# A change to a kernel

A Trainium2 kernel in raw Bass. Each change is traced through the code before it is run; then its result is given, and at the end why.

## The inputs

From the reference program:

~~~python
kernel_name = 'mk_adj_ffn_d1_adj_r2_c61a5a'
~~~

The reference program's inputs, by name, type and shape:

~~~text
x: float32 [8, 1024, 128]
adj: int32 [8, 1024, 1024]
L0_gnn_W: float32 [128, 128]
L0_gnn_a: float32 [1, 256]
L0_ffn_Wr: float32 [128, 8]
L0_ffn_br: float32 [8]
L0_ffn_W1: float32 [8, 128, 128]
L0_ffn_b1: float32 [8, 128]
L0_ffn_g1: float32 [8, 128]
L0_ffn_be1: float32 [8, 128]
L0_ffn_m1: float32 [8, 128]
L0_ffn_v1: float32 [8, 128]
L0_ffn_W2: float32 [8, 128, 128]
L0_ffn_b2: float32 [8, 128]
L0_ffn_g2: float32 [8, 128]
L0_ffn_be2: float32 [8, 128]
L0_ffn_m2: float32 [8, 128]
L0_ffn_v2: float32 [8, 128]
L0_ffn_Wo: float32 [8, 128, 128]
L0_ffn_bo: float32 [8, 128]
~~~

## The kernel

This version passes the check below.

~~~python
from contextlib import ExitStack
import concourse.bass as bass
from concourse import mybir
P = 128
F32 = mybir.dt.float32
F32R = mybir.dt.float32r
BF16 = mybir.dt.bfloat16
I32 = mybir.dt.int32
ALU = mybir.AluOpType
ACT = mybir.ActivationFunctionType
AX_X = mybir.AxisListType.X
LN_EPS = 1e-5
BN_EPS = 1e-3
SLOPE = 0.2
MASKED = 1e30
DVE_SHARE, ACT_SHARE, POOL_SHARE = range(0, 4), range(4, 6), range(6, 8)
LAG = 3
def gat_moe(nc, x, adj, gnn_W, gnn_a, Wr, br, W1, b1, g1, be1, m1, v1, W2, b2, g2, be2, m2, v2, Wo, bo, out):
    B, N, D = x.shape
    E, _, H = W1.shape
    U = N // P
    NT = N // P
    assert B == 8 and U == 8 and E == 8 and D == P and H == P
    TOK = B * P
    HALF = TOK // 2
    x_tiles = x.rearrange("b (t p) d -> b p t d", p=P)
    out_groups = out.rearrange("b (t p) d -> t p b d", p=P)
    ctx = ExitStack()
    with ctx:
        def sb(name, shape, dt=F32):
            return ctx.enter_context(nc.sbuf_tensor(name, shape, dt))
        def sem(name):
            return ctx.enter_context(nc.semaphore(name))
        ident = sb("ident", [P, P])
        big = sb("big", [P, 1])
        minus_half = sb("minus_half", [P, 2 * E])
        neg_r = sb("neg_r", [P, B, N])
        neg_r02 = sb("neg_r02", [P, B, N])
        neg_l08 = sb("neg_l08", [P, B * U])
        h_all = sb("h_all", [P, B, NT, D])
        adj_t = sb("adj_t", [P, 2, N], I32)
        x_t = sb("x_t", [P, 4, D])
        mask = sb("mask", [P, 2, N], BF16)
        score = sb("score", [P, N])
        probs = sb("probs", [P, N])
        probsT = sb("probsT", [P, NT, P])
        row_min = sb("row_min", [P, 2])
        row_sum = sb("row_sum", [P, 2])
        row_rcp = sb("row_rcp", [P, 2])
        x1 = sb("x1", [P, 3 * TOK])
        stats = sb("stats", [P, 6])
        pro_stats = sb("pro_stats", [P, NT, 6])
        pro_mv = sb("pro_mv", [P, 2, NT, 2])
        pro_var = sb("pro_var", [P, 2, NT])
        pro_rstd = sb("pro_rstd", [P, NT])
        pro_shift = sb("pro_shift", [P, NT])
        mean_var = sb("mean_var", [P, B, 2])
        var_eps = sb("var_eps", [P, B])
        rstd = sb("rstd", [P, B])
        xn_y = sb("xn_y", [P, TOK])
        xT_hi = sb("xT_hi", [P, TOK], F32R)
        xT_lo = sb("xT_lo", [P, TOK], F32R)
        hidden = sb("hidden", [P, 2, TOK])
        a1, a2 = hidden[:, 0], hidden[:, 1]
        a1_hi = sb("a1_hi", [P, TOK], F32R)
        a1_lo = sb("a1_lo", [P, TOK], F32R)
        a2_hi = sb("a2_hi", [P, TOK], F32R)
        a2_lo = sb("a2_lo", [P, TOK], F32R)
        route_b = sb("route_b", [P, E, P])
        W1_hi = sb("W1_hi", [P, E * H], F32R)
        W1_lo = sb("W1_lo", [P, E * H], F32R)
        W2_hi = sb("W2_hi", [P, E * H], F32R)
        W2_lo = sb("W2_lo", [P, E * H], F32R)
        Wo_hi = sb("Wo_hi", [P, E * D], F32R)
        Wo_lo = sb("Wo_lo", [P, E * D], F32R)
        Wr_sb = sb("Wr_sb", [P, E])
        node_sum = sb("node_sum", [P, TOK // 2])
        meanT = sb("meanT", [P, P])
        br_b = sb("br_b", [P, E])
        prm_rows = sb("prm_rows", [P, P])
        prm = sb("prm", [P, 10 * E])
        bn_s = sb("bn_s", [P, 2 * E])
        bn_t = sb("bn_t", [P, 2 * E])
        neg_t2 = sb("neg_t2", [P, E])
        t2_diag = sb("t2_diag", [P, E * E])
        bo_sb = sb("bo_sb", [E, D])
        y_const = sb("y_const", [E, D])
        W_sb = sb("W_sb", [P, D])
        a_cols = sb("a_cols", [P, 2])
        W_aug = sb("W_aug", [P, D + 2])
        neg_r_col = sb("neg_r_col", [P, NT])
        logits = sb("logits", [P, E])
        logit_max = sb("logit_max", [P, 1])
        logit_off = sb("logit_off", [P, E])
        route_e = sb("route_e", [P, E])
        route_sum = sb("route_sum", [P, 1])
        route_rcp = sb("route_rcp", [P, 1])
        route = sb("route", [P, E])
        routeT = sb("routeT", [E, P])
        yc_T = sb("yc_T", [P, P])
        pro_x = hidden
        pro_xn = xn_y
        pro_xnT = x1[:, TOK:2 * TOK]
        s2_b = xn_y[:]
        W1_raw = x1[:, 2 * TOK:3 * TOK]
        Wo_raw = h_all[:, B - 1]
        W2_raw = route_b[:].rearrange("p e h -> p (e h)")
        bank = ctx.enter_context(nc.psum_tensor("bank", [P, 8, 512], F32))
        za = bank[:, 0:2, :].rearrange("p a n -> p (a n)")
        zb = bank[:, 2:4, :].rearrange("p a n -> p (a n)")
        yb = bank[:, 4:6, :].rearrange("p a n -> p (a n)")
        ptb = bank[:, 6, :]
        ob = bank[:, 7, :]
        pro_h = bank[:, 2:6, :].rearrange("p a (c n) -> p (a c) n", c=2)
        adj_loaded = [sem(f"adj_loaded{i}") for i in range(2)]
        xt_loaded = [sem(f"xt_loaded{i}") for i in range(4)]
        prox_loaded = [sem(f"prox_loaded{i}") for i in range(2)]
        gnn_loaded = sem("gnn_loaded")
        prm_loaded = sem("prm_loaded")
        w_loaded = sem("w_loaded")
        stored = sem("stored")
        consts = sem("consts")
        ident_ready = sem("ident_ready")
        rows_clear = sem("rows_clear")
        WT_psum = sem("WT_psum")
        WT_ready = sem("WT_ready")
        wl_psum = sem("wl_psum")
        wl_ready = sem("wl_ready")
        prm_psum = sem("prm_psum")
        prm_ready = sem("prm_ready")
        bn_step = sem("bn_step")
        s2_psum = sem("s2_psum")
        s2_ready = sem("s2_ready")
        W1_hi_ready = sem("W1_hi_ready")
        W2_scaled = sem("W2_scaled")
        W2_hi_ready = sem("W2_hi_ready")
        Wo_hi_ready = sem("Wo_hi_ready")
        W1_lo_ready = sem("W1_lo_ready")
        W2_lo_ready = sem("W2_lo_ready")
        Wo_lo_ready = sem("Wo_lo_ready")
        yc_psum = sem("yc_psum")
        yc_ready = sem("yc_ready")
        pst = sem("pst")
        pag = sem("pag")
        pve = sem("pve")
        prs = sem("prs")
        psh = sem("psh")
        pxn = sem("pxn")
        pT = sem("pT")
        pTc = sem("pTc")
        ph = sem("ph")
        phc = sem("phc")
        pl = sem("pl")
        pr = sem("pr")
        prc = sem("prc")
        pr02 = sem("pr02")
        mask_ready = sem("mask_ready")
        e_ready = sem("e_ready")
        score_ready = sem("score_ready")
        p_ready = sem("p_ready")
        rcp_ready = sem("rcp_ready")
        pt_psum = sem("pt_psum")
        pt_copied = sem("pt_copied")
        o_ready = sem("o_ready")
        x1_ready = sem("x1_ready")
        stats_ready = sem("stats_ready")
        mv_ready = sem("mv_ready")
        var_ready = sem("var_ready")
        rstd_ready = sem("rstd_ready")
        xn_ready = sem("xn_ready")
        xT_psum = sem("xT_psum")
        xhi_ready = sem("xhi_ready")
        xlo_ready = sem("xlo_ready")
        sum_step = sem("sum_step")
        meanT_psum = sem("meanT_psum")
        meanT_ready = sem("meanT_ready")
        lg_psum = sem("lg_psum")
        lg_ready = sem("lg_ready")
        lmax_ready = sem("lmax_ready")
        loff_ready = sem("loff_ready")
        re_ready = sem("re_ready")
        rr_ready = sem("rr_ready")
        route_ready = sem("route_ready")
        rb_psum = sem("rb_psum")
        rb_ready = sem("rb_ready")
        rT_psum = sem("rT_psum")
        rT_ready = sem("rT_ready")
        yc2_psum = sem("yc2_psum")
        yc2_ready = sem("yc2_ready")
        y_ready = sem("y_ready")
        yT_psum = sem("yT_psum")
        out_ready = sem("out_ready")
        z1_ready = sem("z1_ready")
        a1_ready = sem("a1_ready")
        hi1_ready = sem("hi1_ready")
        lo1_ready = sem("lo1_ready")
        z2_ready = sem("z2_ready")
        a2_ready = sem("a2_ready")
        hi2_ready = sem("hi2_ready")
        lo2_ready = sem("lo2_ready")
        z3_done = sem("z3_done")
        def runs(first, last, v):
            return not isinstance(v, int) or first <= v <= last
        def turn(u, s, lag):
            return (u - 1, s - lag) if s >= lag else (u - 2, s - lag + E)
        def early(u, s):
            return isinstance(u, int) and u == 1 and s < LAG
        def ending(u, s):
            return isinstance(u, int) and (u > U or (u == U and s >= LAG - 1))
        def side(u, s):
            return bank[:, 6:8, :].rearrange("p a n -> p (a n)") if ending(u, s) else za
        def score_of(u, s):
            return a2 if early(u, s) and s % 2 == 0 else score[:]
        def await_turns(eng, semaphore, value):
            if not isinstance(value, int) or value > 0:
                eng.wait_ge(semaphore, value)
        def over_groups(eng, body, last):
            body(1)
            with eng.Fori(2, U) as u:
                body(u)
            for u in range(U, last + 1):
                body(u)
        block = ctx.enter_context(nc.Block())
        @block.sync
        def _(sp):
            def load_tile(u, s, wait):
                n = 8 * u + s
                if wait:
                    sp.wait_ge(mask_ready, n - 1)
                sp.dma_start(adj_t[:, s % 2, :], adj[s, bass.ds(u * P, P), :]).then_inc(adj_loaded[s % 2], 16)
                if not isinstance(n, int) or n >= 4:
                    sp.wait_ge(x1_ready, n - 3)
                sp.dma_start(x_t[:, s % 4, :], x[s, bass.ds(u * P, P), :]).then_inc(xt_loaded[s % 4], 16)
            def load_batch(b):
                if b >= 2:
                    sp.wait_ge(pxn, 3 * b - 3)
                sp.dma_start(pro_x[:, b % 2, :].rearrange("p (t d) -> p t d", d=D), x_tiles[b]).then_inc(
                    prox_loaded[b % 2], 16)
            load_batch(0)
            sp.sem_inc(stored, 16)
            sp.dma_start(W_sb[:], gnn_W).then_inc(gnn_loaded, 16)
            sp.dma_start(a_cols[:], gnn_a.rearrange("o (c p) -> p (o c)", c=2), allow_slow_non_contiguous=True).then_inc(gnn_loaded, 16)
            load_batch(1)
            for s in range(2):
                load_tile(0, s, False)
            sp.wait_ge(rows_clear, 1)
            for i, v in enumerate((v1, v2, g1, g2, b1, b2, m1, m2, be1, be2)):
                sp.dma_start(prm_rows[i * E:(i + 1) * E, :], v).then_inc(prm_loaded, 16)
            sp.dma_start(W1_raw.rearrange("p (e h) -> p e h", e=E), W1.rearrange("e d h -> d e h")).then_inc(w_loaded, 16)
            sp.dma_start(route_b[:], W2.rearrange("e d h -> d e h")).then_inc(w_loaded, 16)
            sp.dma_start(Wo_raw, Wo.rearrange("e h d -> h e d")).then_inc(w_loaded, 16)
            sp.dma_start(Wr_sb[:], Wr).then_inc(w_loaded, 16)
            sp.dma_start(br_b[:], br.partition_broadcast(P)).then_inc(w_loaded, 16)
            sp.dma_start(bo_sb[:], bo).then_inc(w_loaded, 16)
            load_batch(2)
            for b in range(2, B):
                if b + 1 < B:
                    load_batch(b + 1)
                load_tile(0, b, True)
            def store(g):
                sp.wait_ge(out_ready, g + 1)
                slot = x1[:, bass.ds((g % 3) * TOK, TOK)].rearrange("p (b d) -> p b d", b=B)
                sp.dma_start(out_groups[g] if isinstance(g, int) else
                             out_groups[bass.ds(g, 1)].rearrange("t p b d -> (t p) b d"), slot).then_inc(stored, 16)
            for s in range(8):
                load_tile(1, s, True)
            with sp.Fori(2, U) as u:
                for s in range(8):
                    load_tile(u, s, True)
                store(u - 2)
            store(U - 2)
            store(U - 1)
            sp.wait_ge(stored, 16 * (U + 1))
        @block.gpsimd
        def _(pool):
            nc.gpsimd.memset(ident[:], 0.0).then_inc(consts, 1)
            nc.gpsimd.memset(big[:], MASKED).then_inc(consts, 1)
            nc.gpsimd.memset(minus_half[:], -0.5).then_inc(consts, 1)
            nc.gpsimd.memset(prm_rows[:], 0.0).then_inc(rows_clear, 1)
            nc.gpsimd.memset(t2_diag[:], 0.0).then_inc(consts, 1)
            pool.wait_ge(consts, 4)
            nc.gpsimd.affine_select(out=ident[:], in_=ident[:], compare_op=ALU.not_equal, fill=1.0, base=0,
                                    pattern=[[-1, P]], channel_multiplier=1).then_inc(ident_ready, 1)
            tt = nc.gpsimd.tensor_tensor
            def score_table(b):
                pool.wait_ge(prc, b + 1)
                nc.gpsimd.tensor_scalar(neg_r02[:, b], neg_r[:, b], SLOPE, 1.0, ALU.mult, ALU.mult).then_inc(pr02, 1)
            def batch_rstd(b):
                pool.wait_ge(pve, b + 1)
                if b >= 1:
                    pool.wait_ge(pxn, 3 * b)
                tt(pro_rstd[:], pro_var[:, b % 2], minus_half[:, 0:NT], ALU.pow).then_inc(prs, 1)
                pool.wait_ge(prs, b + 1)
                if b >= 1:
                    pool.wait_ge(pT, 2 * b)
                for t in POOL_SHARE:
                    last = nc.gpsimd.tensor_scalar(pro_xn[:, t * D:(t + 1) * D], pro_x[:, b % 2, t * D:(t + 1) * D],
                                                   pro_mv[:, b % 2, t, 0:1], pro_rstd[:, t:t + 1], ALU.subtract, ALU.mult)
                last.then_inc(pxn, 1)
            batch_rstd(0)
            batch_rstd(1)
            score_table(0)
            batch_rstd(2)
            pair = [prm[:, 2 * E * i:2 * E * (i + 1)] for i in range(5)]
            pool.wait_ge(prm_ready, 1)
            nc.gpsimd.tensor_scalar(bn_t[:], pair[0], BN_EPS, None, ALU.add).then_inc(bn_step, 1)
            pool.wait_ge(bn_step, 1)
            tt(bn_s[:], bn_t[:], minus_half[:], ALU.pow).then_inc(bn_step, 1)
            for b in range(3, B):
                score_table(b - 2)
                batch_rstd(b)
                if b == 3:
                    pool.wait_ge(bn_step, 2)
                    tt(bn_s[:], bn_s[:], pair[1], ALU.mult).then_inc(bn_step, 1)
                    tt(bn_t[:], pair[2], pair[3], ALU.subtract).then_inc(bn_step, 1)
                    pool.wait_ge(bn_step, 4)
                    tt(bn_t[:], bn_t[:], bn_s[:], ALU.mult).then_inc(bn_step, 1)
                    pool.wait_ge(bn_step, 5)
                    tt(bn_t[:], bn_t[:], pair[4], ALU.add).then_inc(bn_step, 1)
                    pool.wait_ge(bn_step, 6)
                    nc.gpsimd.tensor_scalar(neg_t2[:], bn_t[:, E:2 * E], -1.0, None, ALU.mult).then_inc(bn_step, 1)
                    nc.gpsimd.tensor_copy(t2_diag[:, 0:E * E:E + 1], bn_t[:, E:2 * E]).then_inc(bn_step, 1)
                if b == 5:
                    pool.wait_ge(Wo_hi_ready, 1)
                    tt(Wo_lo[:], Wo_raw.rearrange("p e d -> p (e d)"), Wo_hi[:].bitcast(F32), ALU.subtract).then_inc(Wo_lo_ready, 1)
            score_table(B - 2)
            score_table(B - 1)
            def group_rstd(g):
                pool.wait_ge(var_ready, g + 1)
                await_turns(pool, xn_ready, g)
                nc.gpsimd.tensor_tensor(rstd[:], var_eps[:], minus_half[:, 0:B], ALU.pow).then_inc(rstd_ready, 1)
            def group_sum(g):
                pool.wait_ge(xn_ready, g + 1)
                await_turns(pool, meanT_psum, g)
                tt(node_sum[:], xn_y[:, 0:TOK // 2], xn_y[:, TOK // 2:TOK], ALU.add).then_inc(sum_step, 1)
                pool.wait_ge(sum_step, 3 * g + 1)
                tt(node_sum[:, 0:TOK // 4], node_sum[:, 0:TOK // 4], node_sum[:, TOK // 4:TOK // 2], ALU.add).then_inc(sum_step, 1)
                pool.wait_ge(sum_step, 3 * g + 2)
                tt(node_sum[:, 0:P], node_sum[:, 0:P], node_sum[:, P:2 * P], ALU.add).then_inc(sum_step, 1)
            def iteration(u):
                for s in range(8):
                    if isinstance(u, int) and u == 1 and s == 0:
                        pool.wait_ge(s2_ready, 1)
                        tt(W2_raw, W2_raw, s2_b, ALU.mult).then_inc(W2_scaled, 1)
                        pool.wait_ge(W1_hi_ready, 1)
                        tt(W1_lo[:], W1_raw, W1_hi[:].bitcast(F32), ALU.subtract).then_inc(W1_lo_ready, 1)
                    if s == 1 and runs(0, U - 1, u - 1):
                        group_rstd(u - 1)
                    if isinstance(u, int) and u == 1 and s == 1:
                        pool.wait_ge(W2_hi_ready, 1)
                        tt(W2_lo[:], W2_raw, W2_hi[:].bitcast(F32), ALU.subtract).then_inc(W2_lo_ready, 1)
                    if s == 2 and runs(0, U - 1, u - 1):
                        group_sum(u - 1)
                    ge, e = turn(u, s, LAG + 1)
                    if runs(0, U - 1, ge) and not (isinstance(u, int) and u >= U):
                        pool.wait_ge(hi2_ready, E * ge + e + 1)
                        tt(a2_lo[:], a2, a2_hi[:].bitcast(F32), ALU.subtract).then_inc(lo2_ready, 1)
            over_groups(pool, iteration, U + 1)
        @block.scalar
        def _(act):
            def relu1(u, s):
                g, e = turn(u, s, LAG)
                if not runs(0, U - 1, g):
                    return
                k = E * g + e
                act.wait_ge(z1_ready, k + 1)
                await_turns(act, lo1_ready, k)
                nc.scalar.activation(a1, za, ACT.Relu, bias=bn_t[:, e:e + 1], scale=bn_s[:, e:e + 1]).then_inc(a1_ready, 1)
            def hi1(u, s):
                g, e = turn(u, s, LAG)
                if not runs(0, U - 1, g):
                    return
                k = E * g + e
                act.wait_ge(a1_ready, k + 1)
                await_turns(act, z2_ready, k)
                nc.scalar.activation(a1_hi[:], a1, ACT.Copy).then_inc(hi1_ready, 1)
            def hi2(u, s):
                g, e = turn(u, s, LAG + 1)
                if not runs(0, U - 1, g):
                    return
                k = E * g + e
                act.wait_ge(a2_ready, k + 1)
                await_turns(act, z3_done, k)
                nc.scalar.activation(a2_hi[:], a2, ACT.Copy).then_inc(hi2_ready, 1)
            def copy_pT(u, s, half):
                b = (s - 1) % 8
                m = 8 * u + s - 1
                if not runs(0, 8 * U - 1, m):
                    return
                act.wait_ge(pt_psum, 2 * m + half + 1)
                if half == 0:
                    await_turns(act, o_ready, m)
                nc.scalar.activation(probsT[:, 4 * half:4 * half + 4].rearrange("p t i -> p (t i)"), ptb, ACT.Copy).then_inc(pt_copied, 1)
            def add_edges(u, s):
                if not runs(0, U - 1, u):
                    return
                n = 8 * u + s
                act.wait_ge(adj_loaded[s % 2], 16 * (4 * u + s // 2 + 1))
                await_turns(act, score_ready, n - 1)
                nc.scalar.activation(mask[:, s % 2], adj_t[:, s % 2, :], ACT.Relu, bias=big[:, 0:1], scale=-MASKED).then_inc(mask_ready, 1)
            def exponentials(u, s):
                if not runs(0, U - 1, u):
                    return
                n = 8 * u + s
                act.wait_ge(score_ready, n + 1)
                await_turns(act, pt_psum, 2 * n)
                nc.scalar.activation(probs[:], score_of(u, s), ACT.Exp, bias=row_min[:, s % 2:s % 2 + 1], scale=-1.0,
                                     accum_out=row_sum[:, s % 2:s % 2 + 1]).then_inc(p_ready, 1)
            def step(u, s):
                    n = 8 * u + s
                    g = u - 1
                    if s == LAG + 1 and runs(0, U - 1, g):
                        act.wait_ge(rb_psum, g + 1)
                        await_turns(act, a2_ready, 8 * g)
                        nc.scalar.activation(route_b[:].rearrange("p e f -> p (e f)"), zb, ACT.Copy).then_inc(rb_ready, 1)
                    if early(u, s):
                        add_edges(u, s)
                    copy_pT(u, s, 0)
                    if early(u, s):
                        copy_pT(u, s, 1)
                    else:
                        add_edges(u, s)
                    relu1(u, s)
                    if s == LAG and runs(0, U - 1, g):
                        act.wait_ge(meanT_psum, g + 1)
                        nc.scalar.activation(meanT[:], ob[:, 0:P], ACT.Copy).then_inc(meanT_ready, 1)
                    if not early(u, s):
                        copy_pT(u, s, 1)
                    hi1(u, s)
                    if s == LAG - 1 and runs(0, U - 1, g):
                        act.wait_ge(xT_psum, g + 1)
                        nc.scalar.activation(xT_hi[:], side(u, s), ACT.Copy).then_inc(xhi_ready, 1)
                    if s == LAG and runs(0, U - 1, g):
                        act.wait_ge(loff_ready, g + 1)
                        nc.scalar.activation(route_e[:], logit_off[:], ACT.Exp, accum_out=route_sum[:]).then_inc(re_ready, 1)
                    exponentials(u, s)
                    hi2(u, s)
            def batch_normalise(b):
                act.wait_ge(psh, b + 1)
                if b >= 1:
                    act.wait_ge(pT, 2 * b)
                for t in ACT_SHARE:
                    last = nc.scalar.activation(pro_xn[:, t * D:(t + 1) * D], pro_x[:, b % 2, t * D:(t + 1) * D], ACT.Identity,
                                                bias=pro_shift[:, t:t + 1], scale=pro_rstd[:, t:t + 1])
                last.then_inc(pxn, 1)
            batch_normalise(0)
            for b in range(B + 1):
                for i in range(2 if b < B else 0):
                    act.wait_ge(pT, 2 * b + i + 1)
                    if b >= 1 and i == 0:
                        act.wait_ge(ph, b)
                    half = slice(i * HALF, (i + 1) * HALF)
                    nc.scalar.activation(pro_xnT[:, half], za[:, half], ACT.Copy).then_inc(pTc, 1)
                if b == B:
                    act.wait_ge(s2_psum, 1)
                    nc.scalar.activation(s2_b, za, ACT.Copy).then_inc(s2_ready, 1)
                if b >= 1:
                    copy_pT(0, b - 1, 0)
                    if b == 1:
                        act.wait_ge(consts, 4)
                    add_edges(0, b - 1)
                if b + 1 < B:
                    batch_normalise(b + 1)
                if b >= 1:
                    copy_pT(0, b - 1, 1)
                if b < B:
                    act.wait_ge(pl, 2 * b + 2)
                    if b == B - 1:
                        act.wait_ge(Wo_lo_ready, 1)
                    nc.scalar.activation(h_all[:, b], pro_h[:, :, 0:D], ACT.Copy).then_inc(phc, 1)
                if b == 5:
                    act.wait_ge(yc_psum, 1)
                    nc.scalar.activation(y_const[:], bank[0:E, 0, 0:D], ACT.Copy).then_inc(yc_ready, 1)
                if b < B:
                    act.wait_ge(pr, b + 1)
                    nc.scalar.activation(neg_r[:, b], za, ACT.Copy).then_inc(prc, 1)
                if b >= 1:
                    exponentials(0, b - 1)
                if b == 0:
                    act.wait_ge(prm_psum, 1)
                    nc.scalar.activation(prm[:], bank[:, 6, 0:10 * E], ACT.Copy).then_inc(prm_ready, 1)
                    act.wait_ge(w_loaded, 16 * 6)
                    nc.scalar.activation(Wo_hi[:], Wo_raw.rearrange("p e d -> p (e d)"), ACT.Copy).then_inc(Wo_hi_ready, 1)
                if b == 1:
                    nc.scalar.activation(W1_hi[:], W1_raw, ACT.Copy).then_inc(W1_hi_ready, 1)
            def iteration(u):
                for s in range(8):
                    if u is not None and not (isinstance(u, int) and u > U and s > 5):
                        step(u, s)
                    if isinstance(u, int) and u == 1 and s == 1:
                        act.wait_ge(W2_scaled, 1)
                        nc.scalar.activation(W2_hi[:], W2_raw, ACT.Copy).then_inc(W2_hi_ready, 1)
            over_groups(act, iteration, U + 1)
        @block.vector
        def _(dve):
            v = nc.vector
            dve.wait_ge(WT_psum, 1)
            v.tensor_copy(W_aug[:, 0:D], bank[:, 6, 0:D]).then_inc(WT_ready, 1)
            dve.wait_ge(wl_psum, 1)
            v.tensor_copy(W_aug[:, D:D + 2], bank[:, 0, 0:2]).then_inc(wl_ready, 1)
            def batch(b):
                return pro_x[:, b % 2, :].rearrange("p (t d) -> p t d", d=D)
            def batch_stats(b):
                dve.wait_ge(prox_loaded[b % 2], 16 * (b // 2 + 1))
                for t in range(NT):
                    last = v.bn_stats(pro_stats[:, t, :], batch(b)[:, t, :])
                last.then_inc(pst, 1)
                dve.wait_ge(pst, b + 1)
                if b >= 2:
                    dve.wait_ge(pxn, 3 * b - 3)
                for t in range(NT):
                    last = v.bn_aggr(pro_mv[:, b % 2, t, :], pro_stats[:, t, :])
                last.then_inc(pag, 1)
                dve.wait_ge(pag, b + 1)
                v.tensor_scalar(pro_var[:, b % 2], pro_mv[:, b % 2, :, 1], LN_EPS, None, ALU.add).then_inc(pve, 1)
            def batch_shift(b):
                dve.wait_ge(prs, b + 1)
                if b >= 1:
                    dve.wait_ge(pxn, 3 * b)
                v.scalar_tensor_tensor(pro_shift[:], pro_mv[:, b % 2, :, 0], -1.0, pro_rstd[:], ALU.mult, ALU.mult).then_inc(psh, 1)
            def batch_normalise(b):
                if b >= 1:
                    dve.wait_ge(pT, 2 * b)
                for t in DVE_SHARE:
                    last = v.tensor_scalar(pro_xn[:, t * D:(t + 1) * D], pro_x[:, b % 2, t * D:(t + 1) * D],
                                           pro_mv[:, b % 2, t, 0:1], pro_rstd[:, t:t + 1], ALU.subtract, ALU.mult)
                last.then_inc(pxn, 1)
            def batch_scores(b):
                dve.wait_ge(ph, b + 1)
                v.tensor_scalar(neg_r_col[:], pro_h[:, :, D + 1], -1.0, None, ALU.mult).then_inc(pl, 1)
                v.tensor_scalar(neg_l08[:, b * U:(b + 1) * U], pro_h[:, :, D], -(1.0 - SLOPE), None, ALU.mult).then_inc(pl, 1)
            def x1_tile(um, b):
                return x1[:, bass.ds((um % 3) * TOK + b * D, D)]
            def gate2(u, s):
                ge, e = turn(u, s, LAG + 1)
                if not runs(0, U - 1, ge):
                    return
                k = E * ge + e
                dve.wait_ge(z2_ready, k + 1)
                await_turns(dve, lo2_ready, k)
                if e == 0:
                    dve.wait_ge(rb_ready, ge + 1)
                v.scalar_tensor_tensor(a2.rearrange("p (b f) -> p b f", b=B),
                                       zb.rearrange("p (b f) -> p b f", b=B), neg_t2[:, e:e + 1],
                                       route_b[:, e:e + 1, :].to_broadcast([P, B, P]),
                                       ALU.max, ALU.mult).then_inc(a2_ready, 1)
            def scores(u, s):
                await_turns(dve, p_ready, 8 * u + s - early(u, s))
                v.scalar_tensor_tensor(score_of(u, s), neg_r[:, s], neg_l08[:, bass.ds(s * U + u, 1)], neg_r02[:, s],
                                       ALU.add, ALU.min).then_inc(e_ready, 1)
            def older(u, s):
                return (u, s - 2, 8 * u + s - 2) if s >= 2 else (u - 1, s + 6, 8 * u + s - 2)
            def residual(u, s):
                um, b, m = older(u, s)
                if not runs(0, 8 * U - 1, m):
                    return
                dve.wait_ge(o_ready, m + 1)
                dve.wait_ge(rcp_ready, m + 1)
                dve.wait_ge(xt_loaded[b % 4], 16 * (2 * um + b // 4 + 1))
                if b == 0 and runs(3, U - 1, um):
                    dve.wait_ge(stored, 16 * (um - 1))
                v.scalar_tensor_tensor(x1_tile(um, b), ob[:, 0:D], row_rcp[:, s % 2:s % 2 + 1], x_t[:, b % 4, :],
                                       ALU.mult, ALU.add).then_inc(x1_ready, 1)
            def await_residual(u, s):
                um, b, m = older(u, s)
                if not runs(0, 8 * U - 1, m):
                    return
                dve.wait_ge(x1_ready, m + 1)
                await_turns(dve, mv_ready, m)
                if b == 0:
                    await_turns(dve, xn_ready, um)
            def bn_stats(u, s):
                um, b, m = older(u, s)
                if runs(0, 8 * U - 1, m):
                    v.bn_stats(stats[:], x1_tile(um, b)).then_inc(stats_ready, 1)
                    dve.wait_ge(stats_ready, m + 1)
            def bn_aggr(u, s):
                um, b, m = older(u, s)
                if runs(0, 8 * U - 1, m):
                    v.bn_aggr(mean_var[:, b, :], stats[:]).then_inc(mv_ready, 1)
            def await_mask(u, s):
                if runs(0, U - 1, u):
                    dve.wait_ge(e_ready, 8 * u + s + 1)
                    dve.wait_ge(mask_ready, 8 * u + s + 1)
            def reciprocal(u, s):
                m = 8 * u + s - 1
                if runs(0, 8 * U - 1, m):
                    dve.wait_ge(p_ready, m + 1)
                    v.reciprocal(row_rcp[:, 1 - s % 2:2 - s % 2], row_sum[:, 1 - s % 2:2 - s % 2]).then_inc(rcp_ready, 1)
            def mask_scores(u, s):
                if runs(0, U - 1, u):
                    v.tensor_tensor_reduce(score_of(u, s), score_of(u, s), mask[:, s % 2], 1.0, 3e38, ALU.add, ALU.min,
                                           row_min[:, s % 2:s % 2 + 1]).then_inc(score_ready, 1)
            def variance(g):
                if runs(0, U - 1, g):
                    dve.wait_ge(mv_ready, 8 * g + 8)
                    v.tensor_scalar(var_eps[:], mean_var[:, :, 1], LN_EPS, None, ALU.add).then_inc(var_ready, 1)
            def normalise(g):
                if runs(0, U - 1, g):
                    dve.wait_ge(rstd_ready, g + 1)
                    for b in range(B):
                        last = v.tensor_scalar(xn_y[:, b * D:(b + 1) * D], x1_tile(g, b), mean_var[:, b, 0:1],
                                               rstd[:, b:b + 1], ALU.subtract, ALU.mult)
                    last.then_inc(xn_ready, 1)
            def tokens_lo(u, s, g):
                if runs(0, U - 1, g):
                    dve.wait_ge(xhi_ready, g + 1)
                    v.tensor_tensor(xT_lo[:], side(u, s), xT_hi[:].bitcast(F32), ALU.subtract).then_inc(xlo_ready, 1)
            def router_logits(u, s, g):
                if runs(0, U - 1, g):
                    dve.wait_ge(lg_psum, g + 1)
                    await_turns(dve, loff_ready, g)
                    v.scalar_tensor_tensor(logits[:], side(u, s)[:, 0:E], 1.0 / B, br_b[:], ALU.mult, ALU.add).then_inc(lg_ready, 1)
                    dve.wait_ge(lg_ready, g + 1)
                    v.reduce_max(logit_max[:], logits[:], AX_X).then_inc(lmax_ready, 1)
                    dve.wait_ge(lmax_ready, g + 1)
                    v.tensor_scalar(logit_off[:], logits[:], logit_max[:], None, ALU.subtract).then_inc(loff_ready, 1)
            def routing(g):
                if runs(0, U - 1, g):
                    dve.wait_ge(re_ready, g + 1)
                    await_turns(dve, route_ready, g)
                    v.reciprocal(route_rcp[:], route_sum[:]).then_inc(rr_ready, 1)
                    dve.wait_ge(rr_ready, g + 1)
                    v.tensor_scalar(route[:], route_e[:], route_rcp[:], None, ALU.mult).then_inc(route_ready, 1)
            def output(u, s, g):
                if runs(0, U - 1, g):
                    dve.wait_ge(yT_psum, g + 1)
                    slot = x1[:, bass.ds((g % 3) * TOK, TOK)]
                    v.tensor_tensor(slot, slot, side(u, s), ALU.add).then_inc(out_ready, 1)
            def split1(u, s):
                g, e = turn(u, s, LAG)
                if runs(0, U - 1, g):
                    dve.wait_ge(hi1_ready, E * g + e + 1)
                    v.tensor_tensor(a1_lo[:], a1, a1_hi[:].bitcast(F32), ALU.subtract).then_inc(lo1_ready, 1)
            def split2(u, s):
                g, e = turn(u, s, LAG + 1)
                if isinstance(u, int) and u >= U and runs(0, U - 1, g):
                    dve.wait_ge(hi2_ready, E * g + e + 1)
                    v.tensor_tensor(a2_lo[:], a2, a2_hi[:].bitcast(F32), ALU.subtract).then_inc(lo2_ready, 1)
            def route_transposed(u, s, g):
                if runs(0, U - 1, g):
                    dve.wait_ge(rT_psum, g + 1)
                    v.tensor_copy(routeT[:], side(u, s)[0:E, 0:P]).then_inc(rT_ready, 1)
            def constants(u, s, g):
                if runs(0, U - 1, g):
                    dve.wait_ge(yc2_psum, g + 1)
                    await_turns(dve, y_ready, g)
                    v.tensor_copy(yc_T[:], side(u, s)[:, 0:P]).then_inc(yc2_ready, 1)
            def mixture(g):
                if runs(0, U - 1, g):
                    dve.wait_ge(z3_done, 8 * g + 8)
                    dve.wait_ge(yc2_ready, g + 1)
                    v.tensor_tensor(xn_y[:].rearrange("p (b f) -> p b f", b=B), yb.rearrange("p (b f) -> p b f", b=B),
                                    yc_T[:].unsqueeze(1).to_broadcast([P, B, P]), ALU.add).then_inc(y_ready, 1)
            def early_step(u, s):
                if s == 1:
                    residual(u, s)
                    await_residual(u, s)
                    bn_stats(u, s)
                    bn_aggr(u, s)
                    variance(u - 1)
                    scores(u, s)
                else:
                    scores(u, s)
                    residual(u, s)
                    await_residual(u, s)
                    bn_stats(u, s)
                    bn_aggr(u, s)
                await_mask(u, s)
                reciprocal(u, s)
                if s == LAG - 1:
                    tokens_lo(u, s, u - 1)
                mask_scores(u, s)
                if s == 1:
                    normalise(u - 1)
            def step(u, s, columns=None):
                if early(u, s):
                    early_step(u, s)
                    return
                g = u - 1
                residual(u, s)
                await_residual(u, s)
                if runs(0, U - 1, u):
                    scores(u, s)
                if columns:
                    if s + 2 < B:
                        batch_shift(s + 2)
                    columns(s + 1)
                bn_stats(u, s)
                await_mask(u, s)
                reciprocal(u, s)
                bn_aggr(u, s)
                mask_scores(u, s)
                if s == 1:
                    variance(g)
                if s == LAG:
                    router_logits(u, s, g)
                gate2(u, s)
                if s == LAG:
                    routing(g)
                if s == LAG - 1:
                    tokens_lo(u, s, g)
                if s == LAG + 2:
                    output(u, s, u - 2)
                split1(u, s)
                if s == LAG + 3:
                    route_transposed(u, s, g)
                if s == LAG + 4:
                    constants(u, s, g)
                if s == LAG + 1:
                    mixture(u - 2)
                if s == LAG - 2:
                    normalise(g)
                split2(u, s)
            batch_stats(0)
            batch_shift(0)
            batch_normalise(0)
            for b in range(B + 1):
                if b + 1 < B:
                    batch_stats(b + 1)
                if b >= 1:
                    dve.wait_ge(pr02, b)
                    step(0, b - 1, batch_scores if b < B else None)
                else:
                    batch_shift(1)
                    batch_scores(0)
                if b + 1 < B:
                    batch_normalise(b + 1)
            dve.wait_ge(pxn, 3 * B)
            def iteration(u):
                for s in range(8):
                    if not (isinstance(u, int) and u > U and s > 5):
                        step(u, s)
            over_groups(dve, iteration, U + 1)
        @block.tensor
        def _(pe):
            mm = nc.tensor.matmul
            pe.wait_ge(ident_ready, 1)
            pe.wait_ge(gnn_loaded, 32)
            nc.tensor.transpose(bank[:, 6, 0:D], W_sb[:], ident[:]).then_inc(WT_psum, 1)
            mm(bank[:, 0, 0:2], W_sb[:], a_cols[:], start=True, stop=True).then_inc(wl_psum, 1)
            def three(z, w_hi, w_lo, a_hi, a_lo, await_lo, clear=True, close=True):
                for w, a, first, final in ((w_hi, a_hi, clear, False), (w_lo, a_hi, False, False), (w_hi, a_lo, False, close)):
                    if a is a_lo:
                        await_lo()
                    for i in range(2):
                        last = mm(z[:, i * HALF:(i + 1) * HALF], w, a[:, i * HALF:(i + 1) * HALF], start=first, stop=final)
                return last
            def transpose_group(z, src, done):
                for b in range(B):
                    last = nc.tensor.transpose(z[:, b * P:(b + 1) * P], src[:, b * P:(b + 1) * P], ident[:])
                last.then_inc(done, 1)
            def layer1(u, s):
                g, e = turn(u, s, LAG)
                if not runs(0, U - 1, g):
                    return None
                k = E * g + e
                if e == 0:
                    pe.wait_ge(xhi_ready if ending(u, s) else xlo_ready, g + 1)
                if ending(u, s):
                    pass
                elif s == LAG + 1 and runs(0, U - 1, u - 1):
                    pe.wait_ge(lg_ready, u)
                elif s == LAG + 3 and runs(0, U - 1, u - 2):
                    pe.wait_ge(out_ready, u - 1)
                elif s == LAG + 4 and runs(0, U - 1, u - 1):
                    pe.wait_ge(rT_ready, u)
                elif s == 0 and runs(0, U - 1, u - 2):
                    pe.wait_ge(yc2_ready, u - 1)
                await_turns(pe, a1_ready, k)
                w = slice(e * H, (e + 1) * H)
                def await_lo():
                    if e == 0:
                        pe.wait_ge(xlo_ready, g + 1)
                three(za, W1_hi[:, w], W1_lo[:, w], xT_hi, xT_lo, await_lo).then_inc(z1_ready, 1)
                return k
            def transpose_probs(u, s, half):
                m = 8 * u + s - 1
                if not runs(0, 8 * U - 1, m):
                    return
                if half == 0:
                    pe.wait_ge(p_ready, m + 1)
                await_turns(pe, pt_copied, 2 * m + half)
                for t in range(4):
                    q = 4 * half + t
                    last = nc.tensor.transpose(ptb[:, t * P:(t + 1) * P], probs[:, q * P:(q + 1) * P], ident[:])
                last.then_inc(pt_psum, 1)
            def layer3(u, s):
                g, e = turn(u, s, LAG + 2)
                if not runs(0, U - 1, g):
                    return
                k = E * g + e
                pe.wait_ge(hi2_ready, k + 1)
                if e == 0:
                    await_turns(pe, y_ready, g)
                w = slice(e * D, (e + 1) * D)
                three(yb, Wo_hi[:, w], Wo_lo[:, w], a2_hi, a2_lo, lambda: pe.wait_ge(lo2_ready, k + 1),
                      e == 0, e == E - 1).then_inc(z3_done, 1)
            def layer2(u, s):
                g, e = turn(u, s, LAG + 1)
                if not runs(0, U - 1, g):
                    return
                k = E * g + e
                pe.wait_ge(hi1_ready, k + 1)
                await_turns(pe, a2_ready, k)
                if e == 0:
                    pe.wait_ge(rb_ready, g + 1)
                w = slice(e * H, (e + 1) * H)
                three(zb, W2_hi[:, w], W2_lo[:, w], a1_hi, a1_lo, lambda: pe.wait_ge(lo1_ready, k + 1)).then_inc(z2_ready, 1)
            def attend(u, s, halves=(0, 1)):
                m = 8 * u + s - 1
                b = (s - 1) % 8
                if not runs(0, 8 * U - 1, m):
                    return
                g = u - 1
                for i in halves:
                    if i == 0:
                        await_turns(pe, x1_ready, m)
                        if s == LAG and runs(0, U - 1, g):
                            pe.wait_ge(meanT_ready, g + 1)
                    pe.wait_ge(pt_copied, 2 * m + i + 1)
                    for t in range(4 * i, 4 * i + 4):
                        last = mm(ob[:, 0:D], probsT[:, t, :], h_all[:, b, t, :], start=(t == 0), stop=(t == NT - 1))
                    if i == 1:
                        last.then_inc(o_ready, 1)
            def step(u, s):
                    g = u - 1
                    mine = runs(0, U - 1, g)
                    first = isinstance(u, int) and u == 1 and s == LAG
                    if not first:
                        transpose_probs(u, s, 0)
                    k1 = layer1(u, s)
                    if first:
                        transpose_probs(u, s, 0)
                    if s == LAG and mine:
                        pe.wait_ge(sum_step, 3 * g + 3)
                        await_turns(pe, x1_ready, 8 * u + s - 1 if runs(0, 8 * U, 8 * u + s - 1) else 8 * U)
                        nc.tensor.transpose(ob[:, 0:P], node_sum[:, 0:P], ident[:]).then_inc(meanT_psum, 1)
                    layer2(u, s)
                    transpose_probs(u, s, 1)
                    z = side(u, s)
                    if s >= LAG - 1 and s != LAG + 1 and k1 is not None and not ending(u, s):
                        pe.wait_ge(a1_ready, k1 + 1)
                    if s == LAG - 1 and mine:
                        pe.wait_ge(xn_ready, g + 1)
                        transpose_group(z, xn_y, xT_psum)
                    if s == LAG and mine:
                        pe.wait_ge(meanT_ready, g + 1)
                        mm(z[:, 0:E], meanT[:], Wr_sb[:], start=True, stop=True).then_inc(lg_psum, 1)
                    if s == LAG + 2 and runs(0, U - 1, u - 2):
                        pe.wait_ge(y_ready, u - 1)
                        if ending(u, s):
                            pe.wait_ge(lg_ready, min(u, U))
                            await_turns(pe, yc2_ready, u - 1)
                        transpose_group(z, xn_y, yT_psum)
                    if s == LAG + 3 and mine:
                        if ending(u, s):
                            pe.wait_ge(out_ready, u - 1)
                        mm(z[0:E, 0:P], route[:], ident[:], start=True, stop=True).then_inc(rT_psum, 1)
                    if s == LAG + 4 and mine:
                        pe.wait_ge(rT_ready, g + 1)
                        mm(z[:, 0:P], y_const[:], routeT[:], start=True, stop=True).then_inc(yc2_psum, 1)
                    layer3(u, s)
                    attend(u, s)
                    if s == LAG and mine:
                        pe.wait_ge(route_ready, g + 1)
                        await_turns(pe, a2_ready, 8 * g)
                        for e in range(E):
                            last = nc.tensor.transpose(zb[:, e * P:(e + 1) * P], route[:, e:e + 1].to_broadcast([P, P]), ident[:])
                        last.then_inc(rb_psum, 1)
            for b in range(B + 1):
                if b < B:
                    pe.wait_ge(pxn, 3 * b + 3)
                    if b == 0:
                        pe.wait_ge(WT_ready, 1)
                        pe.wait_ge(wl_ready, 1)
                    else:
                        pe.wait_ge(prc, b)
                    for t in range(NT):
                        last = nc.tensor.transpose(za[:, t * P:(t + 1) * P], pro_xn[:, t * D:(t + 1) * D], ident[:])
                        if t % 4 == 3:
                            last.then_inc(pT, 1)
                else:
                    pe.wait_ge(bn_step, 8)
                    pe.wait_ge(prc, B)
                    for e in range(E):
                        last = nc.tensor.transpose(za[:, e * P:(e + 1) * P], bn_s[:, E + e:E + e + 1].to_broadcast([P, P]), ident[:])
                    last.then_inc(s2_psum, 1)
                if b >= 1:
                    if b == 2:
                        pe.wait_ge(prm_ready, 1)
                    transpose_probs(0, b - 1, 0)
                if b < B:
                    if b >= 1:
                        pe.wait_ge(phc, b)
                    for t in range(NT):
                        if t % 4 == 0:
                            pe.wait_ge(pTc, 2 * b + t // 4 + 1)
                        last = mm(pro_h[:, t, 0:D + 2], pro_xnT[:, t * P:(t + 1) * P], W_aug[:, 0:D + 2], start=True, stop=True)
                    last.then_inc(ph, 1)
                if b >= 1:
                    transpose_probs(0, b - 1, 1)
                if b == 5:
                    pe.wait_ge(bn_step, 8)
                    pe.wait_ge(w_loaded, 16 * 6)
                    for e in range(E):
                        mm(bank[0:E, 0, 0:D], t2_diag[:, e * E:(e + 1) * E], Wo_raw[:, e, :], start=(e == 0), stop=False)
                    mm(bank[0:E, 0, 0:D], ident[0:E, 0:E], bo_sb[:], start=False, stop=True).then_inc(yc_psum, 1)
                if b >= 1:
                    attend(0, b - 1, (0,))
                if b < B:
                    pe.wait_ge(pl, 2 * b + 1)
                    if b == 5:
                        pe.wait_ge(yc_ready, 1)
                    for t in range(NT):
                        last = nc.tensor.transpose(za[:, t * P:(t + 1) * P], neg_r_col[:, t:t + 1].to_broadcast([P, P]), ident[:])
                    last.then_inc(pr, 1)
                if b >= 1:
                    attend(0, b - 1, (1,))
                if b == 0:
                    pe.wait_ge(prm_loaded, 16 * 10)
                    nc.tensor.transpose(bank[:, 6, 0:P], prm_rows[:], ident[:]).then_inc(prm_psum, 1)
            def iteration(u):
                for s in range(8):
                    if isinstance(u, int) and u == 1 and s == LAG:
                        pe.wait_ge(W1_lo_ready, 1)
                        pe.wait_ge(s2_ready, 1)
                    if isinstance(u, int) and u == 1 and s == LAG + 1:
                        pe.wait_ge(W2_lo_ready, 1)
                        pe.wait_ge(Wo_lo_ready, 1)
                        pe.wait_ge(yc_ready, 1)
                    if not (isinstance(u, int) and u > U and s > 5):
                        step(u, s)
            over_groups(pe, iteration, U + 1)
_INS = ["x", "adj", "L0_gnn_W", "L0_gnn_a", "L0_ffn_Wr", "L0_ffn_br", "L0_ffn_W1", "L0_ffn_b1", "L0_ffn_g1",
        "L0_ffn_be1", "L0_ffn_m1", "L0_ffn_v1", "L0_ffn_W2", "L0_ffn_b2", "L0_ffn_g2", "L0_ffn_be2", "L0_ffn_m2",
        "L0_ffn_v2", "L0_ffn_Wo", "L0_ffn_bo"]
def kernel(**inputs):
    import numpy as np
    import concourse.bacc as bacc
    from concourse.bass_utils import run_bass_kernel_spmd
    nc = bacc.Bacc("TRN2", target_bir_lowering=False, num_devices=1)
    arrays, args = {}, []
    for name in _INS:
        a = np.ascontiguousarray(inputs[name])
        arrays["in_" + name] = a
        args.append(nc.dram_tensor("in_" + name, a.shape, mybir.dt.from_np(a.dtype), kind="ExternalInput").ap())
    out = nc.dram_tensor("out_0", arrays["in_x"].shape, F32, kind="ExternalOutput").ap()
    gat_moe(nc, *args, out)
    r = run_bass_kernel_spmd(nc, [arrays], core_ids=[0])
    return r.results[0]["out_0"]
~~~

## The check

Each version is built for the chip and then run in the instruction-level simulator with its race detector on. The run must end, and the outputs must be finite and agree with the reference within bounds. A version can fail by a data race, a semaphore race, a deadlock, NaN or inf, wrong values, a read of memory that it has not written, or a refusal by the build. The simulator fills memory that was never written with NaN and refuses most reads of bytes that still belong to an earlier tile.

## Change 1, to the kernel above

~~~diff
--- before.py
+++ after.py
@@ -346,11 +346,11 @@
                         tt(W1_lo[:], W1_raw, W1_hi[:].bitcast(F32), ALU.subtract).then_inc(W1_lo_ready, 1)
                     if s == 1 and runs(0, U - 1, u - 1):
                         group_rstd(u - 1)
-                    if isinstance(u, int) and u == 1 and s == 1:
+                    if s == 2 and runs(0, U - 1, u - 1):
+                        group_sum(u - 1)
+                    if isinstance(u, int) and u == 1 and s == 2:
                         pool.wait_ge(W2_hi_ready, 1)
                         tt(W2_lo[:], W2_raw, W2_hi[:].bitcast(F32), ALU.subtract).then_inc(W2_lo_ready, 1)
-                    if s == 2 and runs(0, U - 1, u - 1):
-                        group_sum(u - 1)
                     ge, e = turn(u, s, LAG + 1)
                     if runs(0, U - 1, ge) and not (isinstance(u, int) and u >= U):
                         pool.wait_ge(hi2_ready, E * ge + e + 1)
@@ -406,17 +406,25 @@
                 await_turns(act, pt_psum, 2 * n)
                 nc.scalar.activation(probs[:], score_of(u, s), ACT.Exp, bias=row_min[:, s % 2:s % 2 + 1], scale=-1.0,
                                      accum_out=row_sum[:, s % 2:s % 2 + 1]).then_inc(p_ready, 1)
+            def tokens_hi(u, s):
+                if runs(0, U - 1, u - 1):
+                    act.wait_ge(xT_psum, u)
+                    nc.scalar.activation(xT_hi[:], side(u, s), ACT.Copy).then_inc(xhi_ready, 1)
             def step(u, s):
                     n = 8 * u + s
                     g = u - 1
                     if s == LAG + 1 and runs(0, U - 1, g):
                         act.wait_ge(rb_psum, g + 1)
                         await_turns(act, a2_ready, 8 * g)
+                        if isinstance(u, int) and u == 1:
+                            act.wait_ge(W2_lo_ready, 1)
                         nc.scalar.activation(route_b[:].rearrange("p e f -> p (e f)"), zb, ACT.Copy).then_inc(rb_ready, 1)
                     if early(u, s):
                         add_edges(u, s)
                     copy_pT(u, s, 0)
                     if early(u, s):
+                        if s == LAG - 1:
+                            tokens_hi(u, s)
                         copy_pT(u, s, 1)
                     else:
                         add_edges(u, s)
@@ -427,9 +435,8 @@
                     if not early(u, s):
                         copy_pT(u, s, 1)
                     hi1(u, s)
-                    if s == LAG - 1 and runs(0, U - 1, g):
-                        act.wait_ge(xT_psum, g + 1)
-                        nc.scalar.activation(xT_hi[:], side(u, s), ACT.Copy).then_inc(xhi_ready, 1)
+                    if s == LAG - 1 and not early(u, s):
+                        tokens_hi(u, s)
                     if s == LAG and runs(0, U - 1, g):
                         act.wait_ge(loff_ready, g + 1)
                         nc.scalar.activation(route_e[:], logit_off[:], ACT.Exp, accum_out=route_sum[:]).then_inc(re_ready, 1)
@@ -487,7 +494,7 @@
                 for s in range(8):
                     if u is not None and not (isinstance(u, int) and u > U and s > 5):
                         step(u, s)
-                    if isinstance(u, int) and u == 1 and s == 1:
+                    if isinstance(u, int) and u == 1 and s == 2:
                         act.wait_ge(W2_scaled, 1)
                         nc.scalar.activation(W2_hi[:], W2_raw, ACT.Copy).then_inc(W2_hi_ready, 1)
             over_groups(act, iteration, U + 1)
@@ -668,11 +675,11 @@
                     bn_aggr(u, s)
                 await_mask(u, s)
                 reciprocal(u, s)
-                if s == LAG - 1:
-                    tokens_lo(u, s, u - 1)
                 mask_scores(u, s)
                 if s == 1:
                     normalise(u - 1)
+                if s == LAG - 1:
+                    tokens_lo(u, s, u - 1)
             def step(u, s, columns=None):
                 if early(u, s):
                     early_step(u, s)
@@ -837,11 +844,14 @@
                         await_turns(pe, x1_ready, 8 * u + s - 1 if runs(0, 8 * U, 8 * u + s - 1) else 8 * U)
                         nc.tensor.transpose(ob[:, 0:P], node_sum[:, 0:P], ident[:]).then_inc(meanT_psum, 1)
                     layer2(u, s)
+                    if early(u, s) and s == LAG - 1:
+                        pe.wait_ge(xn_ready, g + 1)
+                        transpose_group(za, xn_y, xT_psum)
                     transpose_probs(u, s, 1)
                     z = side(u, s)
                     if s >= LAG - 1 and s != LAG + 1 and k1 is not None and not ending(u, s):
                         pe.wait_ge(a1_ready, k1 + 1)
-                    if s == LAG - 1 and mine:
+                    if s == LAG - 1 and mine and not early(u, s):
                         pe.wait_ge(xn_ready, g + 1)
                         transpose_group(z, xn_y, xT_psum)
                     if s == LAG and mine:
~~~

### Trace

**1. Hunks in order.**
- Pool `iteration`: the `W2_lo` build moves from u=1, s=1 to u=1, s=2, and `group_sum(u - 1)` now precedes it. Touches `W2_raw` (= `route_b`), `W2_hi`, `W2_lo`, `node_sum`, `sum_step`.
- ACT: new helper `tokens_hi` (`side`, `xT_hi`, `xT_psum`, `xhi_ready`). The `route_b` copy at u=1, s=4 gains `act.wait_ge(W2_lo_ready, 1)`. For early s=2, `tokens_hi` sits between the two `copy_pT` halves.
- ACT: the old `xT_hi` copy is replaced by `tokens_hi` under `not early`.
- ACT `iteration`: the `W2_hi` copy moves from s=1 to s=2.
- DVE `early_step`: `tokens_lo` moves below `mask_scores` (`xT_lo`, `za`, `xlo_ready`).
- PE: at (1,2) the `xn_y` transposes into `za` (banks 0-1) come before `transpose_probs(u, s, 1)`; the old place is skipped when early.

**2. Pool order.** At u=1, s=0 Pool waits `s2_ready` 1, scales `W2_raw`, waits `W1_hi_ready` and builds `W1_lo`. At s=1 it runs `group_rstd(0)`, waiting `var_ready` 1. At s=2 it runs `group_sum(0)`: `xn_ready` 1, then sums with `sum_step` 1, 2, 3. Only then comes `W2_hi_ready` 1. `turn(1,2,4)` gives group -1, so nothing else runs in that step. At s=4 it waits `hi2_ready` 1. For u≥2 only `group_sum` was at s=2, so the text is equivalent there.

**3. What did the old order protect?** Formerly `W2_lo` preceded `group_sum(0)`, so `sum_step` 3 implied that `W2_raw` had been read. The chain continued through PE's `meanT_psum`, `lg_psum`, the routing, and `rb_psum` to ACT's write of `route_b`. `W2_raw` is `route_b`, so the new order breaks that chain: `sum_step` 3 can be reached before `W2_lo` reads. PE's own `W2_lo_ready` wait is at the top of (1,4), after the `rb_psum` increment of (1,3), so it does not guard the write. The added `act.wait_ge(W2_lo_ready, 1)` directly before the ACT write does. It applies at u=1, the only trip in which `W2_raw` is live.

**4. Other `route_b` accesses.** The scaling write by Pool is followed by `W2_scaled`, which ACT waits for before `W2_hi`. Pool's `W2_lo` waits `W2_hi_ready`, so `W2_lo_ready` 1 covers the ACT read as well. `gate2` reads `route_b` only after `rb_ready` 1. PE's first `W2_hi`/`W2_lo` use is `layer2(1,4)`, below `pe.wait_ge(W2_lo_ready, 1)`. Nothing reads either in between.

**5. `xn_y` as `s2_b`.** Does moving `W2_hi` drop the order between Pool's read of `s2_b` and `normalise(0)`? `normalise(0)` waits `rstd_ready` 1, produced by a Pool instruction after the scaling. Each Q7 core goes through its queue in order, and the completion needs all eight. Both tensors use the same partitions per core. ACT's `W2_scaled` wait, at the end of s=1 before, was not part of that chain.

**6. PE at (1,2).** `transpose_probs(1,2,0)`: m=9, waits `p_ready` 10 and `pt_copied` 18, ends with `pt_psum` 19. `layer1` and `layer2` have groups below 0 and emit nothing; `k1` is None. Then `xn_ready` 1, eight transposes into `za`, `xT_psum` 1. Then half 1 waits `pt_copied` 19 and gives `pt_psum` 20. The old block is skipped by `not early(u, s)`, so `xT_psum` is incremented once.
Who last used `za`? ACT's copy to `s2_b`, completed at `s2_ready`; Pool waited for it before `rstd_ready`, and DVE's `xn_ready` follows. The write is ordered behind that read.

**7. ACT at (1,2).** `add_edges(1,2)` waits `score_ready` 9. `copy_pT` half 0 waits `pt_psum` 19 and `o_ready` 9, gives `pt_copied` 19. `tokens_hi` waits `xT_psum` 1, reads banks 0-1, gives `xhi_ready` 1. Half 1 waits `pt_psum` 20. `exponentials(1,2)` waits `score_ready` 11 and `pt_psum` 20. Then `W2_scaled` and the `W2_hi` copy.

**8. DVE at (1,2).** `scores` waits `p_ready` 9 (exp of (1,0), last reader of `a2`), `residual` waits `o_ready` 9, `await_mask` waits `mask_ready` 11, and `reciprocal` waits `p_ready` 10. `mask_scores` gives `score_ready` 11, then `tokens_lo` waits `xhi_ready` 1 and gives `xlo_ready` 1. Its neighbours share no bytes with `xT_lo` or `za`.

**9. Is there a cycle?** ACT's `tokens_hi` needs PE, which needs `xn_ready` 1, from DVE at the end of (1,1), which needs `rstd_ready` 1, from Pool, which needs `var_ready` 1 from DVE's `variance(0)` earlier in (1,1). None needs ACT of (1,2). `W2_hi_ready` needs ACT past `exponentials(1,2)`: DVE's `score_ready` 11 now no longer waits for `tokens_lo`, and PE's half 1 needs `pt_copied` 19 and, for the transposes ahead of it, `xn_ready` 1. Pool's `W2_lo` needs that and, for `group_sum(0)` ahead of it, `xn_ready` 1. ACT's new wait at (1,4) needs Pool's s=2 work, with no return edge from (1,4). PE's `layer1(1,3)` waits `xlo_ready` 1, given by DVE in (1,2). The graph has no cycle.

**10. PSUM conflicts at (1,2).** PE in bank 6 for half 1 runs beside ACT reading banks 0-1: different banks. `pt_copied` 19 guards bank 6, and DVE's `ob` read is bank 7, which `attend(1,2)` respects through `x1_ready` 9. PE's next `za` write is `layer1(1,3)`, after `xlo_ready` 1, hence after both reads. The PSUM rule on concurrent use of one bank by two engines is kept, as the Trainium skill's PSUM page demands.

**11. Reused small buffers.** `a2` at (1,2) is read by `exponentials`; `gate2(1,4)` comes after `scores(1,3)`, which waits `p_ready` 11. The two halves of `probsT` are guarded by `o_ready` 9 as before. `node_sum` is read by PE after `sum_step` 3.

**12. Later trips.** In the loop `early` is False, so `tokens_hi(u, s)` stands where the old copy stood, with `xT_psum` ≥ u, equal to g+1. At u=8 `side` is banks 6-7 on PE, ACT and DVE alike, at the old positions. At u=9, g=8 and `runs(0, 7, 8)` suppresses it.

**13. Weighing.** No new operand types or memory appear, and every increment count is kept. The riskiest new access is ACT's overwrite of `route_b` against Pool's later `W2_lo` read, closed by `act.wait_ge(W2_lo_ready, 1)`. No fault was found, so the version is expected to pass.

Verdict before the run: it passes the check (chance of passing: 94 in 100).

### Result

The version passed the check.

## Why change 1 passed

A near version failed with a data race:

~~~text
RaceCondition: Single-core race (core 0)
WRITE(route_b) without proper synchronization with prior op READ(route_b) which is Pool instruction #59, but this WRITE is only synchronized with Pool instructions through #58.
Prior Instruction I-402 :  PL TensorTensor wait:S[W2_hi_ready]>=1 out=[dt.float32r@W2_lo_set:[[1024, 128], [1, 1024]]] in=[dt.float32@route_b_set:[[1024, 128], [1, 1024]], dt.float32@W2_hi_set:[[1024, 128], [1, 1024]]] op=AluOpType.subtract  update:S[W2_lo_ready]++1
[cut]
~~~

From that version to this one:

~~~diff
--- before.py
+++ after.py
@@ -417,4 +417,6 @@
                         act.wait_ge(rb_psum, g + 1)
                         await_turns(act, a2_ready, 8 * g)
+                        if isinstance(u, int) and u == 1:
+                            act.wait_ge(W2_lo_ready, 1)
                         nc.scalar.activation(route_b[:].rearrange("p e f -> p (e f)"), zb, ACT.Copy).then_inc(rb_ready, 1)
                     if early(u, s):
~~~

`W2_raw` is a view of `route_b`, so Pool's `W2_lo` subtraction must read it before ACT copies `zb` over `route_b` at u=1, s=4. In the kernel before the change, `W2_lo` was issued at s=1, ahead of `group_sum(0)`. PE's wait `sum_step` ≥ 3 led through `meanT_psum`, `meanT_ready`, `lg_psum`, the router and `route_ready` to `rb_psum`, and so covered that read.

The change puts `group_sum(0)` first, so that chain now stops one Pool instruction short. PE's `pe.wait_ge(W2_lo_ready, 1)` does not help, because it stands at the top of s=4, after the transposes that increment `rb_psum` at s=3. The line that restores the order is `act.wait_ge(W2_lo_ready, 1)`, directly before the ACT copy.

The near version lacks only that wait. Its message names Pool instruction #59, the subtraction on `route_b_set` that updates `W2_lo_ready`, and says that the write is ordered only through #58, likely the last add of `group_sum(0)`. The rule comes from the message and the code: a write needs a wait that covers the last earlier read by each other engine. ACT's own `W2_hi` read is also covered, since Pool waits for `W2_hi_ready` first.

On a chip. No chip run of this version is shown, and a pass in the simulator leaves that open.

The trace in hindsight. The forecast was right. Step 3 decided it: it found that `sum_step` 3 no longer covers the `W2_lo` read, ruled out PE's wait at s=4, and closed the risk with the new ACT wait. The near version's message shows that same pair.

Step 2 is false in "For u≥2 only `group_sum` was at s=2": `turn(2, 2, 4)` is (0, 6), so the `a2_lo` subtraction also runs there, after `group_sum` in both versions. The other counts, such as `pt_psum` 19 and 20 and `score_ready` 11, recount correctly.

The pass agrees with step 9's claim of no cycle and step 10's claim on `za` in the simulator. No step rested on left-out lines.

To carry over. When a read of an aliased buffer is moved behind the instruction whose semaphore had covered it, follow that semaphore's chain to the next writer of the same bytes and check that a wait that covers the moved read stands before that write.
